# Cross-attention block in raw engine programs: hi/lo split projections, packed score matmuls, software pipeline over (token block, channel group) units

A Trainium2 kernel in raw Bass, reviewed for correctness before it was run.

## The reference

~~~python
import numpy as np
import jax
import jax.numpy as jnp
def _softmax(x, axis=-1):
    return jax.nn.softmax(x, axis=axis)
def _gelu(x):
    return jax.nn.gelu(x, approximate=True)
def _silu(x):
    return jax.nn.silu(x)
def _sigmoid(x):
    return jax.nn.sigmoid(x)
def _layernorm(x, axis=-1, eps=1e-05):
    m = jnp.mean(x, axis=axis, keepdims=True)
    v = jnp.var(x, axis=axis, keepdims=True)
    return (x - m) / jnp.sqrt(v + eps)
def _scatter_add(tgt, idx, src, axis=0):
    return tgt.at[idx].add(src)
def _segment_sum(src, seg, n):
    return jax.ops.segment_sum(src, seg, n)
kernel_name = 'mk_xattn_seq_d1_seqx_r2_015b94'
def setup_inputs(seed: int=0):
    np.random.seed(seed)
    _w = jnp.asarray
    def _rec_inputs():
        import jax
        import jax.numpy as jnp
        _rk = jax.random.key(seed)
        x = -0.0001108 + 0.9999 * jax.random.normal(jax.random.fold_in(_rk, 1), (2, 2048, 640), jnp.float32)
        _lenS = 2048 - jax.random.randint(jax.random.fold_in(_rk, 7), (2,), 0, max(1, 2048 // 4) + 1, jnp.int32)
        _lenS2 = 77 - jax.random.randint(jax.random.fold_in(_rk, 8), (2,), 0, max(1, 77 // 4) + 1, jnp.int32)
        _ctx_2048P = jax.random.normal(jax.random.fold_in(_rk, 11), (2, 16, 1024), jnp.float32)
        _ctx_2048c = jax.random.dirichlet(jax.random.fold_in(_rk, 511), 0.3 * jnp.ones((16,), jnp.float32), (2, 77))
        _ctx_2048t = jnp.einsum('bsk,bkd->bsd', _ctx_2048c, _ctx_2048P)
        _ctx_2048t = _ctx_2048t * jax.lax.rsqrt(jnp.mean(jnp.square(_ctx_2048t)) + 1e-12) * 0.953939
        ctx_2048 = -0.000395056 + 1.00006 * (_ctx_2048t + 0.3 * jax.random.normal(jax.random.fold_in(_rk, 611), (2, 77, 1024), jnp.float32))
        return (x, ctx_2048)
    x, ctx_2048 = _rec_inputs()
    def _L0_xattn_setup():
        import jax, jax.numpy as jnp
        import numpy as np
        NUM_HEADS = 20
        TEXT_LEN = 77
        IP_SCALE = 1.0
        def _attend(q, k, v, sm_scale):
            scores = jnp.einsum('bhsd,bhld->bhsl', q, k) * sm_scale
            probs = jax.nn.softmax(scores, axis=-1)
            return jnp.einsum('bhsl,bhld->bhsd', probs, v)
        def _split_heads(x, h):
            b, s, c = x.shape
            return x.reshape(b, s, h, c // h).transpose(0, 2, 1, 3)
        def _merge_heads(x):
            b, h, s, d = x.shape
            return x.transpose(0, 2, 1, 3).reshape(b, s, h * d)
        key = jax.random.key(seed)
        ks = jax.random.split(key, 8)
        B, S, C, CC, L = (8, 2048, 640, 1024, TEXT_LEN + 4)
        sd_q = 1.0 / np.sqrt(C)
        sd_kv = 1.0 / np.sqrt(CC)
        return {'hidden_states': jax.random.normal(ks[0], (B, S, C), jnp.float32), 'encoder_hidden_states': jax.random.normal(ks[1], (B, L, CC), jnp.float32), 'Wq': jax.random.normal(ks[2], (C, C), jnp.float32) * sd_q, 'Wk': jax.random.normal(ks[3], (C, CC), jnp.float32) * sd_kv, 'Wv': jax.random.normal(ks[4], (C, CC), jnp.float32) * sd_kv, 'Wk_ip': jax.random.normal(ks[5], (C, CC), jnp.float32) * sd_kv, 'Wv_ip': jax.random.normal(ks[6], (C, CC), jnp.float32) * sd_kv, 'Wo': jax.random.normal(ks[7], (C, C), jnp.float32) * sd_q, 'bo': jnp.zeros((C,), jnp.float32)}
    _L0_xattn_all = _L0_xattn_setup()
    _L0_xattn_in = {k: v for k, v in _L0_xattn_all.items() if k in ('Wq', 'Wk', 'Wv', 'Wk_ip', 'Wv_ip', 'Wo', 'bo')}
    del _L0_xattn_all
    return {'x': x, 'ctx_2048': ctx_2048, 'L0_xattn_Wq': _L0_xattn_in['Wq'], 'L0_xattn_Wk': _L0_xattn_in['Wk'], 'L0_xattn_Wv': _L0_xattn_in['Wv'], 'L0_xattn_Wk_ip': _L0_xattn_in['Wk_ip'], 'L0_xattn_Wv_ip': _L0_xattn_in['Wv_ip'], 'L0_xattn_Wo': _L0_xattn_in['Wo'], 'L0_xattn_bo': _L0_xattn_in['bo']}
def reference(x, ctx_2048, L0_xattn_Wq, L0_xattn_Wk, L0_xattn_Wv, L0_xattn_Wk_ip, L0_xattn_Wv_ip, L0_xattn_Wo, L0_xattn_bo):
    import jax
    import jax.numpy as jnp
    def _L0_xattn_ref(hidden_states, encoder_hidden_states, Wq, Wk, Wv, Wk_ip, Wv_ip, Wo, bo):
        import jax, jax.numpy as jnp
        import numpy as np
        NUM_HEADS = 20
        TEXT_LEN = 77
        IP_SCALE = 1.0
        def _attend(q, k, v, sm_scale):
            scores = jnp.einsum('bhsd,bhld->bhsl', q, k) * sm_scale
            probs = jax.nn.softmax(scores, axis=-1)
            return jnp.einsum('bhsl,bhld->bhsd', probs, v)
        def _split_heads(x, h):
            b, s, c = x.shape
            return x.reshape(b, s, h, c // h).transpose(0, 2, 1, 3)
        def _merge_heads(x):
            b, h, s, d = x.shape
            return x.transpose(0, 2, 1, 3).reshape(b, s, h * d)
        residual = hidden_states
        B, S, C = hidden_states.shape
        H = NUM_HEADS
        D = C // H
        sm_scale = 1.0 / jnp.sqrt(jnp.asarray(D, hidden_states.dtype))
        text = encoder_hidden_states[:, :TEXT_LEN, :]
        ip = encoder_hidden_states[:, TEXT_LEN:, :]
        q = _split_heads(hidden_states @ Wq.T, H)
        k = _split_heads(text @ Wk.T, H)
        v = _split_heads(text @ Wv.T, H)
        out_text = _merge_heads(_attend(q, k, v, sm_scale))
        k_ip = _split_heads(ip @ Wk_ip.T, H)
        v_ip = _split_heads(ip @ Wv_ip.T, H)
        out_ip = _merge_heads(_attend(q, k_ip, v_ip, sm_scale))
        out = out_text + IP_SCALE * out_ip
        out = out @ Wo.T + bo
        return out + residual
    x = _L0_xattn_ref(x, ctx_2048, L0_xattn_Wq, L0_xattn_Wk, L0_xattn_Wv, L0_xattn_Wk_ip, L0_xattn_Wv_ip, L0_xattn_Wo, L0_xattn_bo)
    return x
_drawn_inputs = setup_inputs
def setup_inputs(seed=0):
    import zlib
    import numpy as np
    out = dict(_drawn_inputs(seed))
    spreads = {'L0_xattn_bo': (0.0, 0.1)}
    factors = {}
    for name, (base, spread) in spreads.items():
        noise = np.random.default_rng([zlib.crc32(name.encode()), seed]).standard_normal(out[name].shape)
        drawn = base * np.exp(spread * noise) if base else spread * noise
        out[name] = jnp.asarray(drawn.astype(out[name].dtype))
    for name, factor in factors.items():
        out[name] = (out[name] * factor).astype(out[name].dtype)
    return out
~~~

## The kernel

A first version; none has passed the check yet.

The kernel computes text cross-attention with output projection, bias and residual for 8 token blocks of 512. It walks 40 units of (block, group of four heads), and each engine runs its own instruction stream ordered by hand-placed semaphores. Near-fp32 accuracy comes from splitting operands into float32r or fp16 high and low parts. One 97-row contraction yields three score products and subtracts the row maximum, and the value matmuls use four 32-column tiles. Setup staging buffers share SBUF with the attention buffers, and all eight PSUM banks are in use.

~~~python
import numpy as np
from contextlib import ExitStack
import concourse.bass as bass
from concourse import mybir
F32 = mybir.dt.float32
F32R = mybir.dt.float32r
F16 = mybir.dt.float16
ALU = mybir.AluOpType
ACT = mybir.ActivationFunctionType
AX_X = mybir.AxisListType.X
HEADS = 20
P = 128
TB = 512
MM32 = 3
def xattn_kernel(nc, x, ctx, wq, wk, wv, wo, bo, out):
    NB, _, G, _ = x.shape
    C = G * P
    HG = HEADS // G
    D = C // HEADS
    CC = ctx.shape[1]
    BL = ctx.shape[2]
    B = 2
    L = BL // B
    BPB = NB // B
    NU = NB * G
    TT = TB // P
    SCALE = float(D) ** -0.5
    TINY = 1e-30
    RS = 3
    KR = 3 * D + 1
    def split(u):
        return u // G, u % G
    def slot_uses(u):
        t, g = split(u)
        per_block = len([h for h in range(G) if h % RS == g % RS])
        return per_block * t + g // RS + 1
    def slot_before(u):
        g = u % G
        return next(v for v in range(u - 1, u - 2 * G, -1) if v % G % RS == g % RS)
    def out_tiles(s):
        t, g = split(s)
        if not 1 <= t <= NB:
            return []
        return [(t - 1, k) for k in {1: (0, 1), 2: (2, 3), 3: (4,)}.get(g, ())]
    def attn_splits(s):
        t, g = split(s)
        if g == 4 and 0 <= t < NB:
            return [(t, c) for c in (0, 1, 2)]
        if g == 0 and 1 <= t <= NB:
            return [(t - 1, c) for c in (3, 4)]
        return []
    STEPS = range(-2, NU + 5)
    with ExitStack() as stack:
        def sb(name, shape, dt, into=stack):
            return into.enter_context(nc.sbuf_tensor(name, shape, dt))
        def sem(name):
            return stack.enter_context(nc.semaphore(name))
        wq_hi = sb("wq_hi", [P, G, C], F32R)
        wq_lo = sb("wq_lo", [P, G, C], F32R)
        wo_hi = sb("wo_hi", [P, G, C], F32R)
        wo_lo = sb("wo_lo", [P, G, C], F32R)
        k_packed = sb("k_packed", [P, G, HG, BL], F32R)
        k_diag = sb("k_diag", [P, G, B, HG * L], F32R)
        v_hi = sb("v_hi", [L, B, C], F16)
        v_lo = sb("v_lo", [L, B, C], F16)
        v_scale = sb("v_scale", [P, G], F32)
        v_inv = sb("v_inv", [P, G], F32)
        bias = sb("bias", [P, G], F32)
        ident = sb("ident", [P, P], F32)
        ones = sb("ones", [L, D], F16)
        x_f = sb("x_f", [P, G, TB], F32)
        x_hi = sb("x_hi", [P, G, TB], F32R)
        x_lo = sb("x_lo", [P, G, TB], F32R)
        q_hi = sb("q_hi", [P, RS, TB], F32R)
        q_lo = sb("q_lo", [P, RS, TB], F32R)
        q_packed = sb("q_packed", [P, RS, HG, TB], F32R)
        mx = sb("mx", [P, RS, HG, TT], F32)
        mxT = sb("mxT", [HG * TT, RS, P], F32R)
        early = ExitStack()
        stage_a = sb("stage_a", [P, CC, C], F32, early)
        stage_b = sb("stage_b", [P, CC, C], F32, early)
        ctx_sb = sb("ctx_sb", [P, CC, BL], F32, early)
        vT = sb("vT", [P, G, BL], F32, early)
        k_hi = sb("k_hi", [P, G, BL], F32R, early)
        k_lo = sb("k_lo", [P, G, BL], F32R, early)
        early.close()
        p_f = sb("p_f", [L, 2, TB], F32)
        p_hi = sb("p_hi", [L, HG, TB], F16)
        p_lo = sb("p_lo", [L, HG, TB], F16)
        rden = sb("rden", [P, TB], F32)
        attn = sb("attn", [P, G, TB], F32)
        attn_hi = sb("attn_hi", [P, G, TB], F32R)
        attn_lo = sb("attn_lo", [P, G, TB], F32R)
        x_res = sb("x_res", [P, RS, TB], F32)
        out_sb = sb("out_sb", [P, RS, TB], F32)
        def bank(name):
            return stack.enter_context(nc.psum_tensor(name, [P, 512], F32))
        ps_q, ps_o, ps_pv, ps_den = bank("ps_q"), bank("ps_o"), bank("ps_pv"), bank("ps_den")
        ps_s = [bank("ps_s0"), bank("ps_s1")]
        ps_m = [bank("ps_m0"), bank("ps_m1")]
        ps_mT = ps_m[0][0:HG * TT, 512 - P:512]
        wq_in, wk_in, wv_in, wo_in, ctx_in, bias_in = (sem(n) for n in (
            "wq_in", "wk_in", "wv_in", "wo_in", "ctx_in", "bias_in"))
        wq_hi_done, wq_lo_done, wo_hi_done, wo_lo_done = (sem(n) for n in (
            "wq_hi_done", "wq_lo_done", "wo_hi_done", "wo_lo_done"))
        zero_done, const_done, diag_done, kpack_in = (sem(n) for n in ("zero_done", "const_done", "diag_done", "kpack_in"))
        kproj_done, khi_done, klo_done = (sem(n) for n in ("kproj_done", "khi_done", "klo_done"))
        vproj_done, vmax_done, vinv_done, vT_done, vtr_done, vhi_done, vlo_done = (sem(n) for n in (
            "vproj_done", "vmax_done", "vinv_done", "vT_done", "vtr_done", "vhi_done", "vlo_done"))
        x_in, xhi_done, xlo_done = sem("x_in"), sem("xhi_done"), sem("xlo_done")
        q_done, qhi_done, qlo_done = sem("q_done"), sem("qhi_done"), sem("qlo_done")
        pack_in = [sem(f"pack_in{i}") for i in range(RS)]
        PACK = 16 * (3 * HG + 1)
        ms_done, max_done, mT_done, mT_copied = sem("ms_done"), sem("max_done"), sem("mT_done"), sem("mT_copied")
        s_done, pf_done, phi_done = sem("s_done"), sem("pf_done"), sem("phi_done")
        plo_dve, plo_pool = sem("plo_dve"), sem("plo_pool")
        pv_done, rden_done, norm_done = sem("pv_done"), sem("rden_done"), sem("norm_done")
        ahi_done, alo_done = sem("ahi_done"), sem("alo_done")
        o_done, outs_done = sem("o_done"), sem("outs_done")
        res_in = [sem(f"res_in{i}") for i in range(RS)]
        out_in = [sem(f"out_in{i}") for i in range(RS)]
        block = stack.enter_context(nc.Block())
        @block.sync
        def _(sp):
            sp.dma_start(stage_a[:, 0:G, :], wq).then_inc(wq_in, 16)
            sp.dma_start(x_f[:, :, :], x[0]).then_inc(x_in, 16)
            sp.dma_start(ctx_sb[:, :, :], ctx).then_inc(ctx_in, 16)
            sp.dma_start(stage_b[:, :, :], wk).then_inc(wk_in, 16)
            sp.dma_start(bias[:, :], bo).then_inc(bias_in, 16)
            sp.wait_ge(wq_hi_done, G)
            sp.wait_ge(wq_lo_done, G)
            sp.dma_start(stage_a[:, :, :], wv).then_inc(wv_in, 16)
            sp.wait_ge(kproj_done, G)
            sp.dma_start(stage_b[:, 0:G, :], wo).then_inc(wo_in, 16)
            sp.wait_ge(khi_done, G)
            sp.wait_ge(klo_done, G)
            for i in range(HG):
                for row, src in ((0, k_hi), (D, k_hi), (2 * D, k_lo)):
                    sp.dma_start(k_packed[row:row + D, :, i, :].bitcast(F32),
                                 src[D * i:D * (i + 1), :, :].bitcast(F32)).then_inc(kpack_in, 16)
            def load_x(t):
                sp.wait_ge(xhi_done, G * t)
                sp.wait_ge(xlo_done, G * t)
                sp.dma_start(x_f[:, :, :], x[t]).then_inc(x_in, 16)
            def load_max(u):
                t, g = split(u)
                sp.wait_ge(mT_copied, u + 1)
                if slot_before(u) >= 0:
                    sp.wait_ge(s_done, HG * (slot_before(u) + 1))
                sp.dma_start(q_packed[3 * D:KR, g % RS, :, :].bitcast(F32).rearrange("o i (a c) -> o (i a) c", c=P),
                             mxT[:, g % RS, :].bitcast(F32)).then_inc(pack_in[g % RS], 16)
            def pack_q(u):
                t, g = split(u)
                if slot_before(u) >= 0:
                    sp.wait_ge(s_done, HG * (slot_before(u) + 1))
                sp.wait_ge(qhi_done, u + 1)
                for row, src, done in ((0, q_hi, None), (2 * D, q_hi, None), (D, q_lo, qlo_done)):
                    if done is not None:
                        sp.wait_ge(done, u + 1)
                    for i in range(HG):
                        sp.dma_start(q_packed[row:row + D, g % RS, i, :].bitcast(F32),
                                     src[D * i:D * (i + 1), g % RS, :].bitcast(F32)).then_inc(pack_in[g % RS], 16)
            for s in STEPS:
                if 0 <= s + 1 < NU:
                    load_max(s + 1)
                if 0 <= s + 2 < NU:
                    pack_q(s + 2)
                if s % G == 3 and 0 <= s // G + 2 < NB:
                    load_x(s // G + 2)
        @block.gpsimd
        def _(pool):
            nc.gpsimd.memset(k_diag[:, :, :, :].bitcast(F32), 0.0).then_inc(const_done, 1)
            pool.wait_ge(const_done, 1)
            nc.gpsimd.memset(k_packed[3 * D:KR, :, :, :].bitcast(F32), -1.0).then_inc(const_done, 1)
            pool.wait_ge(const_done, 2)
            nc.gpsimd.memset(ones[:, :], 1.0).then_inc(const_done, 1)
            pool.wait_ge(const_done, 3)
            nc.gpsimd.memset(ident[:, :], 0.0).then_inc(zero_done, 1)
            pool.wait_ge(zero_done, 1)
            nc.gpsimd.affine_select(out=ident[:, :], in_=ident[:, :], compare_op=ALU.not_equal, fill=1.0,
                                    base=0, pattern=[[-1, P]], channel_multiplier=1).then_inc(const_done, 1)
            def x_low(t):
                for c in range(G):
                    pool.wait_ge(xhi_done, G * t + c + 1)
                    nc.gpsimd.tensor_tensor(x_lo[:, c, :], x_f[:, c, :], x_hi[:, c, :].bitcast(F32),
                                            ALU.subtract).then_inc(xlo_done, 1)
            x_low(0)
            pool.wait_ge(wo_in, 16)
            for c in range(G):
                pool.wait_ge(wo_hi_done, c + 1)
                nc.gpsimd.tensor_tensor(wo_lo[:, c, :], stage_b[:, c, :], wo_hi[:, c, :].bitcast(F32),
                                        ALU.subtract).then_inc(wo_lo_done, 1)
            for s in STEPS:
                if 0 <= s < NU:
                    for i in (1, 3):
                        pool.wait_ge(phi_done, HG * s + i + 1)
                        pool.wait_ge(pf_done, HG * s + i + 1)
                        if s >= 1:
                            pool.wait_ge(pv_done, s)
                        nc.gpsimd.tensor_tensor(p_lo[:, i, :], p_f[:, i % 2, :], p_hi[:, i, :],
                                                ALU.subtract).then_inc(plo_pool, 1)
                for t, c in attn_splits(s):
                    pool.wait_ge(ahi_done, G * t + c + 1)
                    nc.gpsimd.tensor_tensor(attn_lo[:, c, :], attn[:, c, :], attn_hi[:, c, :].bitcast(F32),
                                            ALU.subtract).then_inc(alo_done, 1)
                if s % G == 3 and 0 <= s // G + 1 < NB:
                    if s < 0:
                        continue
                    x_low(s // G + 1)
        @block.scalar
        def _(act):
            def x_high(t):
                act.wait_ge(x_in, 16 * (t + 1))
                if t >= 1:
                    act.wait_ge(q_done, G * t)
                for c in range(G):
                    nc.scalar.copy(x_hi[:, c, :], x_f[:, c, :]).then_inc(xhi_done, 1)
            act.wait_ge(wq_in, 16)
            for c in range(G):
                nc.scalar.copy(wq_hi[:, c, :], stage_a[:, c, :]).then_inc(wq_hi_done, 1)
            x_high(0)
            def q_high(u):
                t, g = split(u)
                act.wait_ge(q_done, u + 1)
                if slot_before(u) >= 0:
                    act.wait_ge(s_done, HG * (slot_before(u) + 1))
                nc.scalar.copy(q_hi[:, g % RS, :], ps_q[:, :]).then_inc(qhi_done, 1)
            def start_k():
                for g in range(G):
                    act.wait_ge(kproj_done, g + 1)
                    nc.scalar.copy(k_hi[:, g, :], ps_s[g % 2][:, 0:BL]).then_inc(khi_done, 1)
                act.wait_ge(const_done, 1)
                act.wait_ge(khi_done, G)
                for i in range(HG):
                    for b in range(B):
                        rows = slice(D * i, D * (i + 1))
                        nc.scalar.copy(k_diag[rows, :, b, L * i:L * (i + 1)],
                                       k_hi[rows, :, L * b:L * (b + 1)].bitcast(F32)).then_inc(diag_done, 1)
            def start_v():
                for n in range(G * B):
                    act.wait_ge(vtr_done, n + 1)
                    g, b = n // B, n % B
                    nc.scalar.copy(v_hi[:, b, P * g:P * (g + 1)], ps_s[n % 2][0:L, 0:P]).then_inc(vhi_done, 1)
                act.wait_ge(wo_in, 16)
                for c in range(G):
                    nc.scalar.copy(wo_hi[:, c, :], stage_b[:, c, :]).then_inc(wo_hi_done, 1)
            for s in STEPS:
                if s == 0:
                    start_v()
                    act.wait_ge(wo_lo_done, G)
                    act.wait_ge(vlo_done, G * B)
                    act.wait_ge(kpack_in, 16 * 3 * HG)
                for t, c in attn_splits(s):
                    act.wait_ge(norm_done, G * t + c + 1)
                    if t >= 1:
                        act.wait_ge(o_done, G * t)
                    nc.scalar.copy(attn_hi[:, c, :], attn[:, c, :]).then_inc(ahi_done, 1)
                if 0 <= s < NU:
                    for i in range(HG):
                        n = HG * s + i
                        act.wait_ge(s_done, n + 1)
                        if i >= 2 or s >= 1:
                            if i % 2 == 0:
                                act.wait_ge(plo_dve, n // 2)
                            else:
                                act.wait_ge(plo_pool, n // 2)
                        nc.scalar.activation(p_f[:, i % 2, :], ps_s[i % 2][0:L, :], ACT.Exp,
                                             scale=SCALE).then_inc(pf_done, 1)
                        if s >= 1:
                            act.wait_ge(pv_done, s)
                        nc.scalar.activation(p_hi[:, i, :], ps_s[i % 2][0:L, :], ACT.Exp,
                                             scale=SCALE).then_inc(phi_done, 1)
                for t, k in out_tiles(s - 1):
                    act.wait_ge(outs_done, G * t + k + 1)
                    act.dma_start(out[t, k], out_sb[:, k % RS, :]).then_inc(out_in[k % RS], 16)
                if 0 <= s + 1 < NU:
                    g = (s + 1) % G
                    act.wait_ge(mT_done, s + 2)
                    if slot_before(s + 1) >= 0:
                        act.wait_ge(s_done, HG * (slot_before(s + 1) + 1))
                    nc.scalar.copy(mxT[:, g % RS, :], ps_mT).then_inc(mT_copied, 1)
                if s % G == 3 and 0 <= s and s // G + 1 < NB:
                    x_high(s // G + 1)
                if 0 <= s + 2 < NU:
                    q_high(s + 2)
                if s == -2:
                    start_k()
                for t, k in out_tiles(s + 1):
                    n = G * t + k
                    if slot_before(n) >= 0:
                        act.wait_ge(outs_done, slot_before(n) + 1)
                    else:
                        act.wait_ge(phi_done, 1)
                    act.dma_start(x_res[:, k % RS, :], x[t, :, k, :]).then_inc(res_in[k % RS], 16)
            for i in range(RS):
                act.wait_ge(out_in[i], 16 * NB * len([k for k in range(G) if k % RS == i]))
        @block.vector
        def _(dve):
            dve.wait_ge(wq_in, 16)
            for c in range(G):
                dve.wait_ge(wq_hi_done, c + 1)
                nc.vector.tensor_tensor(wq_lo[:, c, :], stage_a[:, c, :], wq_hi[:, c, :].bitcast(F32),
                                        ALU.subtract).then_inc(wq_lo_done, 1)
            def q_low(u):
                t, g = split(u)
                dve.wait_ge(qhi_done, u + 1)
                nc.vector.tensor_tensor(q_lo[:, g % RS, :], ps_q[:, :], q_hi[:, g % RS, :].bitcast(F32),
                                        ALU.subtract).then_inc(qlo_done, 1)
            def start_k():
                for g in range(G):
                    dve.wait_ge(khi_done, g + 1)
                    nc.vector.tensor_tensor(k_lo[:, g, :], ps_s[g % 2][:, 0:BL], k_hi[:, g, :].bitcast(F32),
                                            ALU.subtract).then_inc(klo_done, 1)
            def start_v():
                for g in range(G):
                    dve.wait_ge(vproj_done, g + 1)
                    nc.vector.tensor_reduce(v_scale[:, g:g + 1], ps_s[g % 2][:, 0:BL], AX_X, ALU.max,
                                            apply_absolute_value=True).then_inc(vmax_done, 1)
                    dve.wait_ge(vmax_done, 3 * g + 1)
                    nc.vector.tensor_scalar(v_scale[:, g:g + 1], v_scale[:, g:g + 1], TINY, None,
                                            ALU.max).then_inc(vmax_done, 1)
                    dve.wait_ge(vmax_done, 3 * g + 2)
                    nc.vector.reciprocal(v_inv[:, g:g + 1], v_scale[:, g:g + 1]).then_inc(vmax_done, 1)
                    dve.wait_ge(vmax_done, 3 * g + 3)
                    nc.vector.tensor_scalar(vT[:, g, :], ps_s[g % 2][:, 0:BL], v_inv[:, g:g + 1], None,
                                            ALU.mult).then_inc(vT_done, 1)
                for n in range(G * B):
                    g, b = n // B, n % B
                    dve.wait_ge(vhi_done, n + 1)
                    nc.vector.tensor_tensor(v_lo[:, b, P * g:P * (g + 1)], ps_s[n % 2][0:L, 0:P],
                                            v_hi[:, b, P * g:P * (g + 1)], ALU.subtract).then_inc(vlo_done, 1)
                dve.wait_ge(bias_in, 16)
            for s in STEPS:
                if s == 0:
                    start_v()
                if 0 <= s - 1 < NU:
                    t, g = split(s - 1)
                    dve.wait_ge(pv_done, s)
                    nc.vector.reciprocal(rden[:, :], ps_den[:, :]).then_inc(rden_done, 1)
                    dve.wait_ge(rden_done, s)
                    if t >= 1:
                        dve.wait_ge(ahi_done, G * (t - 1) + g + 1)
                        dve.wait_ge(alo_done, G * (t - 1) + g + 1)
                    nc.vector.scalar_tensor_tensor(attn[:, g, :], ps_pv[:, :], v_scale[:, g:g + 1], rden[:, :],
                                                   ALU.mult, ALU.mult).then_inc(norm_done, 1)
                if 0 <= s < NU:
                    for i in (0, 2):
                        dve.wait_ge(phi_done, HG * s + i + 1)
                        dve.wait_ge(pf_done, HG * s + i + 1)
                        nc.vector.tensor_tensor(p_lo[:, i, :], p_f[:, i % 2, :], p_hi[:, i, :],
                                                ALU.subtract).then_inc(plo_dve, 1)
                if 0 <= s + 1 < NU:
                    g = (s + 1) % G
                    for tt in range(TT):
                        dve.wait_ge(ms_done, TT * (s + 1) + tt + 1)
                        if slot_before(s + 1) >= 0:
                            dve.wait_ge(mT_done, slot_before(s + 1) + 1)
                        nc.vector.tensor_reduce(mx[:, g % RS, :, tt],
                                                ps_m[tt % 2][:, 0:HG * L].rearrange("p (h k) -> p h k", k=L),
                                                AX_X, ALU.max).then_inc(max_done, 1)
                for t, k in out_tiles(s):
                    n = G * t + k
                    dve.wait_ge(o_done, n + 1)
                    dve.wait_ge(res_in[k % RS], 16 * slot_uses(n))
                    if slot_before(n) >= 0:
                        dve.wait_ge(out_in[k % RS], 16 * (slot_uses(n) - 1))
                    nc.vector.scalar_tensor_tensor(out_sb[:, k % RS, :], ps_o[:, :], bias[:, k:k + 1],
                                                   x_res[:, k % RS, :], ALU.add, ALU.add).then_inc(outs_done, 1)
                if 0 <= s + 2 < NU:
                    q_low(s + 2)
                if s == -2:
                    start_k()
        @block.tensor
        def _(pe):
            def project(ps, w_hi, w_lo, a_hi, a_lo, k, ready=None):
                for c in range(G):
                    if ready is not None:
                        ready(c)
                    for n, (w, a) in enumerate(((w_hi, a_hi), (w_lo, a_hi), (w_hi, a_lo))):
                        last = nc.tensor.matmul(ps[:, :], w[:, c, P * k:P * (k + 1)], a[:, c, :],
                                                start=(c == 0 and n == 0), stop=(c == G - 1 and n == MM32 - 1))
                return last
            def project_q(u):
                t, g = split(u)
                def ready(c):
                    if u == 0:
                        pe.wait_ge(wq_hi_done, c + 1)
                        pe.wait_ge(wq_lo_done, c + 1)
                    if g == 0:
                        pe.wait_ge(xhi_done, G * t + c + 1)
                        pe.wait_ge(xlo_done, G * t + c + 1)
                if u >= 1:
                    pe.wait_ge(qlo_done, u)
                project(ps_q, wq_hi, wq_lo, x_hi, x_lo, g, ready).then_inc(q_done, 1)
            def project_ctx(w, ps, g):
                for c in range(CC):
                    last = nc.tensor.matmul(ps[:, 0:BL], w[:, c, P * g:P * (g + 1)], ctx_sb[:, c, :],
                                            start=(c == 0), stop=(c == CC - 1))
                return last
            def start_k():
                pe.wait_ge(wk_in, 16)
                pe.wait_ge(ctx_in, 16)
                for g in range(G):
                    if g >= 2:
                        pe.wait_ge(klo_done, g - 1)
                    project_ctx(stage_b, ps_s[g % 2], g).then_inc(kproj_done, 1)
            def start_v():
                pe.wait_ge(wv_in, 16)
                for g in range(G):
                    if g < 2:
                        pe.wait_ge(klo_done, G)
                    else:
                        pe.wait_ge(vT_done, g - 1)
                    project_ctx(stage_a, ps_s[g % 2], g).then_inc(vproj_done, 1)
                pe.wait_ge(const_done, 4)
                pe.wait_ge(vT_done, G)
                for n in range(G * B):
                    g, b = n // B, n % B
                    if n >= 2:
                        pe.wait_ge(vlo_done, n - 1)
                    nc.tensor.transpose(ps_s[n % 2][0:L, 0:P], vT[:, g, L * b:L * (b + 1)],
                                        ident[:, :]).then_inc(vtr_done, 1)
            def max_scores(u, tt):
                t, g = split(u)
                pe.wait_ge(qhi_done, u + 1)
                if tt >= 2:
                    pe.wait_ge(max_done, TT * u + tt - 1)
                elif u >= 1:
                    pe.wait_ge(max_done, TT * (u - 1) + tt + 3)
                    pe.wait_ge(mT_copied, u)
                nc.tensor.matmul(ps_m[tt % 2][:, 0:HG * L], q_hi[:, g % RS, P * tt:P * (tt + 1)],
                                 k_diag[:, g, t // BPB, :], start=True, stop=True).then_inc(ms_done, 1)
            def transpose_max(u):
                pe.wait_ge(max_done, TT * (u + 1))
                nc.tensor.transpose(ps_mT, mx[:, u % G % RS, :, :].rearrange("p i t -> p (i t)"),
                                    ident[:, :]).then_inc(mT_done, 1)
            def scores(u):
                t, g = split(u)
                b = t // BPB
                pe.wait_ge(pack_in[g % RS], PACK * slot_uses(u))
                for i in range(HG):
                    if i >= 2:
                        pe.wait_ge(phi_done, HG * u + i - 1)
                    elif u >= 1:
                        pe.wait_ge(phi_done, HG * (u - 1) + i + 3)
                    nc.tensor.matmul(ps_s[i % 2][0:L, :], k_packed[0:KR, g, i, L * b:L * (b + 1)],
                                     q_packed[0:KR, g % RS, i, :], start=True, stop=True).then_inc(s_done, 1)
            def values(u):
                t, g = split(u)
                b = t // BPB
                pe.wait_ge(phi_done, HG * (u + 1))
                pe.wait_ge(plo_dve, HG // 2 * (u + 1))
                pe.wait_ge(plo_pool, HG // 2 * (u + 1))
                if u >= 1:
                    pe.wait_ge(norm_done, u)
                for n, (v, p) in enumerate(((v_hi, p_hi), (v_lo, p_hi), (v_hi, p_lo))):
                    for i in range(HG):
                        nc.tensor.matmul(ps_pv[D * i:D * (i + 1), :], v[:, b, P * g + D * i:P * g + D * (i + 1)],
                                         p[:, i, :], start=(n == 0), stop=(n == 2), tile_position=(0, D * i))
                for n, p in enumerate((p_hi, p_lo)):
                    for i in range(HG):
                        last = nc.tensor.matmul(ps_den[D * i:D * (i + 1), :], ones[:, :], p[:, i, :],
                                                start=(n == 0), stop=(n == 1), tile_position=(0, D * i))
                last.then_inc(pv_done, 1)
            def project_out(t, k):
                n = G * t + k
                if k == 0:
                    pe.wait_ge(ahi_done, G * (t + 1))
                    pe.wait_ge(alo_done, G * (t + 1))
                if n >= 1:
                    pe.wait_ge(outs_done, n)
                project(ps_o, wo_hi, wo_lo, attn_hi, attn_lo, k).then_inc(o_done, 1)
            for s in STEPS:
                if s == 0:
                    start_v()
                    pe.wait_ge(vlo_done, G * B)
                if s == 1:
                    pe.wait_ge(wo_lo_done, G)
                if 0 <= s - 1 < NU:
                    values(s - 1)
                if s == 0:
                    pe.wait_ge(kpack_in, 16 * 3 * HG)
                if 0 <= s < NU:
                    scores(s)
                if s == -1:
                    pe.wait_ge(diag_done, HG * B)
                tiles = out_tiles(s)
                if 0 <= s + 1 < NU:
                    max_scores(s + 1, 0)
                    max_scores(s + 1, 1)
                if tiles:
                    project_out(*tiles[0])
                if 0 <= s + 1 < NU:
                    max_scores(s + 1, 2)
                    max_scores(s + 1, 3)
                if 0 <= s + 2 < NU and not tiles[1:]:
                    if not tiles:
                        if 0 <= s + 1 < NU:
                            transpose_max(s + 1)
                        project_q(s + 2)
                    else:
                        transpose_max(s + 1)
                        project_q(s + 2)
                else:
                    if tiles[1:]:
                        project_out(*tiles[1])
                    if 0 <= s + 1 < NU:
                        transpose_max(s + 1)
                    if 0 <= s + 2 < NU:
                        project_q(s + 2)
                if s == -2:
                    start_k()
def kernel(x, ctx_2048, L0_xattn_Wq, L0_xattn_Wk, L0_xattn_Wv, L0_xattn_Wk_ip, L0_xattn_Wv_ip, L0_xattn_Wo,
           L0_xattn_bo):
    import concourse.bacc as bacc
    from concourse.bass_utils import run_bass_kernel_spmd
    Bn, S, C = x.shape
    _, L, CC = ctx_2048.shape
    G = C // P
    NB = Bn * S // TB
    def w_layout(w):
        w = np.asarray(w)
        return np.ascontiguousarray(w.reshape(w.shape[0], -1, P).transpose(2, 1, 0))
    arrays = {
        "x": np.ascontiguousarray(np.asarray(x).reshape(NB, TB, G, P).transpose(0, 3, 2, 1)),
        "ctx": w_layout(np.asarray(ctx_2048).reshape(Bn * L, CC)),
        "wq": w_layout(L0_xattn_Wq),
        "wk": w_layout(L0_xattn_Wk),
        "wv": w_layout(L0_xattn_Wv),
        "wo": w_layout(L0_xattn_Wo),
        "bo": np.ascontiguousarray(np.asarray(L0_xattn_bo).reshape(G, P).T),
    }
    nc = bacc.Bacc("TRN2", target_bir_lowering=False, num_devices=1)
    aps = [nc.dram_tensor(f"in_{n}", a.shape, mybir.dt.from_np(a.dtype), kind="ExternalInput").ap()
           for n, a in arrays.items()]
    out = nc.dram_tensor("out", (NB, G, P, TB), F32, kind="ExternalOutput").ap()
    xattn_kernel(nc, *aps, out)
    r = run_bass_kernel_spmd(nc, [{f"in_{n}": a for n, a in arrays.items()}], core_ids=[0])
    got = r.results[0]["out"]
    return got.transpose(0, 3, 1, 2).reshape(Bn, S, C)
~~~

## The check

The check is the build for the chip, then a run in the instruction-level simulator with its race detector on. The run must end, and the outputs must be finite and agree with the reference within bounds. The ways it can end:

A. it passes
B. a data race: two accesses to the same memory (SBUF, PSUM or DRAM) that nothing orders, a PSUM bank conflict among them
C. a semaphore race: a wait that different increments can meet, or an increment or clear that is not ordered with a wait and can change what the wait sees
D. deadlock or hang: instructions wait on each other for ever, whether the build finds the cycle, the simulator stops, or the run times out
E. NaN or inf turns up in an output or on the way
F. wrong values: finite, but they differ from the reference by more than the check allows
G. a read of memory that was never written or still holds another tile's data, or an access out of bounds
H. the build refuses the kernel: no space, an operand or instruction that the hardware rules do not allow, or a check of the builder such as low-precision accumulation
I. the chip stops the program with an error

## The review, before the run

Sizes: G=5, HG=4, D=32, L=77, NB=8, NU=40, RS=3, KR=97, PACK=208.

**Space.** Permanent buffers take about 150.9 KB per partition, and the late set adds 57.3 KB. The total of about 208.3 KB is under the roughly 212,800 usable bytes. PSUM uses exactly 8 banks. `ps_mT` sits in columns 384..511 of `ps_m0`, past the 308 score columns.

**Aliased staging.**
- `p_f`, `p_hi`, `p_lo` and `rden` overlay `stage_a`. ACT first writes there after `vlo_done >= 10`, so the V projection and transposes are over.
- `attn` and `attn_hi` overlay `wo` in `stage_b`. PE waits `wo_lo_done` at s=1 before `values(0)`, and ACT waits for it at s=0.
- `x_res` and `out_sb` overlay `vT`, `k_hi` and `k_lo`. The first load waits `phi_done >= 1`, which follows `kpack_in >= 192` and `vlo_done`. Safe.

**Three-slot ring.** The slot order is 0 1 2 0 1 per block, so reuse distance is 2, 3 or 5. `slot_before(5)=3`, `slot_before(6)=4` and `slot_before(7)=2` are right. `q_high`, `pack_q`, `load_max` and the `mxT` copy all wait `s_done >= HG*(slot_before+1)`. `scores` itself waited `PACK*slot_uses(u)`, so DMA reads of `q_hi`, `q_lo` and `mxT` are also over. Each use adds 12+1 DMAs, or 208, and no later use can add early.

**PSUM banks.**
- `ps_s`: `phi_done` at `HG*u+i-1` or `HG*(u-1)+i+3` names the previous user of each bank. The `pf` read precedes `phi` on ACT.
- `ps_m`: `max_done` at `4u+tt-1` or `4(u-1)+tt+3` is exact. `mT_copied >= u` protects the transpose corner before `max_scores(u,0)`.
- `ps_q` is freed by `qlo_done`, `ps_o` by `outs_done`, and `ps_pv` and `ps_den` by `norm_done`.
- Four accumulation groups are open in `ps_pv`, one per 32-partition quadrant. The Trainium skill's "PSUM" page clears written bits per bank and quadrant, so the four starts do not disturb each other.

**p buffers.** `plo_dve` and `plo_pool >= n//2` count earlier users of each `p_f` half. `p_hi` waits `pv_done >= s`.

**Deadlock.**
- At s%5==1, PE's second `project_out` needs the first tile's `outs_done`. DVE reaches it after four reductions that PE has already fed.
- At s%5==2, tile 3 needs the store of tile 0. ACT issues that store after its exponentials and before its `mT_done` wait.
- `x_high(1)` at s=3 needs `q_done >= 5`, which PE gives at s=2. `load_x(2)` waits on the same step's splits.
- The tail to s=44 issues the last store. The final `out_in` waits of 256, 256 and 128 match.

**Layout and numerics.**
- Packed rows pair (k_hi,q_hi), (k_hi,q_lo), (k_lo,q_hi) and (-1,max). Row 96 receives 16×128 values in head-then-tile order.
- The shift uses an approximate maximum, but numerator and denominator share it.
- `v_scale` indexes the same channels as `ps_pv`. The host transposes invert correctly. The image-prompt part is empty.

**Least trusted place.** `transpose_max(0)` runs at s=-1 and reads `ident`, while `pe.wait_ge(const_done, 4)` stands only in `start_v` at s=0. What orders it is indirect. `project_q(0)` waits `xlo_done`, raised by Pool instructions that follow the `affine_select`. The skill's "GPSIMD Engine Reference" says an instruction completes only when all eight cores finish, and each core takes instructions in order. That makes `xlo_done` cover `ident`. A detector refusing completion order within Pool would report a race here.

**Second doubt: build rules.**
- `load_max` copies [16,128] into a [1,16,128] view.
- float32r operands are filled by DMA and memset through `.bitcast(F32)`. The DMA casting rule makes the bitcast necessary, but a stricter operand check could object.
- The float32r stationary slice has an odd 77 columns.

No shown rule forbids any of these.

Chances: A 0.60, B 0.11, C 0.04, D 0.04, E 0.01, F 0.05, G 0.03, H 0.11, I 0.01.

Forecast: A.

## The result

The version passed the check.

## Why

One passing run is the only evidence. No earlier try and no run with a part left out is shown, so the reasons below come from the code, and every slip is reasoned, not run.

**Three-slot ring.** The slots in one block run 0 1 2 0 1, so a slot is reused after 2, 3 or 5 units. The arrival count follows this through `return per_block * t + g // RS + 1`. Each use adds 13 DMAs, or 208, and `scores` waits `PACK * slot_uses(u)`.
- Slip: a plain `u // RS + 1` would give 2 for unit 5, whose slot 0 was already filled for units 0 and 3. The wait would be met before its data landed, which is a race. For unit 7 it would give 3 where only two uses exist, so PE would wait for ever.

**Lead against reuse distance.** Projection runs two units ahead, and the shortest reuse distance is also two. In step s ACT has already waited for every `s_done` of unit s before it reaches `q_high(s + 2)`, and `slot_before(s + 2)` is at most s. The explicit `slot_before` wait in `q_high` is therefore met by then.
- Slip: with a lead of three, a distance of two would make ACT wait in step s for all four scores of unit s+1. Heads 2 and 3 of that unit need `phi_done`, which ACT raises only in its next step. That is a deadlock.

**Score banks.** Inside a unit, `pe.wait_ge(phi_done, HG * u + i - 1)` frees the bank that head i-2 used.
- Slip: one less would already be met by the previous unit when i=2. PE could then write `ps_s0` while ACT reads head 0.

**Max banks.** `pe.wait_ge(max_done, TT * u + tt - 1)` does the same for tiles 2 and 3. The transpose corner shares bank `ps_m0`. It is written after `max_done` reaches `TT * (u + 1)`, and `mT_copied` protects it from the next unit's first tile.

**Open accumulation groups.** Four heads accumulate in `ps_pv` at once, each in its own 32 partitions. The Trainium skill's "PSUM — Partial Sum Buffer" clears written bits per bank and quadrant.
- Slip: with two heads in one quadrant at disjoint columns, each with its own start, the second start would clear the first head's bits, and the first head's next matmul would overwrite its partial sum.

**Shared staging.** ACT's first write to `p_f` comes after `act.wait_ge(vlo_done, G * B)`, `act.wait_ge(wo_lo_done, G)` and `act.wait_ge(kpack_in, 16 * 3 * HG)`. The writes to `attn`, `attn_hi`, `attn_lo` and `x_res` all follow from `phi_done` or `pv_done`. All use of the staging data is over by then.

**Identity matrix.** `transpose_max(0)` runs at s=-1, before PE reaches `pe.wait_ge(const_done, 4)`. The order comes from `project_q(0)`, which waits for `xlo_done`; Pool raises it after the `affine_select`.
- Slip: placing `x_low(0)` above the constants would have removed that order.

**Numerics.** The max comes from high parts only, but the same exponentials enter `ps_pv` and `ps_den`, so the shift cancels. The three products leave out low times low, and what rounding the low parts loses is dropped as well.

**Not settled.** No error figure is printed, so the margin to the bounds is unknown. The run does not tell which of several overlapping orders the race detector relied on. It also does not show that every explicit wait is needed.

## On a chip

The pass leaves open the `ident` read at s=-1: the skill's "GPSIMD Engine Reference" says consecutive Pool instructions are no barrier between the eight cores, and that a later instruction's completion covers an earlier one is inferred from each core working in order. Whether float32r splitting and the ScalarE `Exp` table keep the same error margin on silicon is also open; nothing shown measures this kernel there.

## The review in hindsight

The forecast was right. What decided it was replacing the formulas by numbers: the slot order 0 1 2 0 1, `slot_before(6)=4`, 208 per use, and the previous user of each bank behind the `phi_done` and `max_done` counts. The `ident` suspicion was also traced to the order it rests on, by following `project_q(0)` to `xlo_done` and back along Pool's program; the review left open whether the detector accepts completion order within Pool.

The staging list has a gap. It says `attn` and `attn_hi` overlay `wo` in `stage_b`. If both groups are laid out in code order from one base, `attn` spans bytes 14,336 to 24,576 and so also covers the end of `stage_a`. `attn_lo` covers the end of `stage_b` and most of `ctx_sb`, and `x_res` covers the last 832 bytes of `ctx_sb`. None of these was named. They are safe because PE's last reads, of the key weights in `start_k` and of `ctx_sb` and the value weights in `start_v`, come before `vlo_done` reaches 10.

The review also listed waits as the protection without noting that several are doubled. `pe.wait_ge(wo_lo_done, G)` at s=1, for example, is already implied by ACT's wait at s=0 through `phi_done`.

## What to carry to other kernels

When the slot order restarts with each block and the ring length does not divide the number of units in a block, write out the slot sequence and derive both the previous holder and the arrival count from it; here a uniform quotient would go wrong in both directions. Compare the pipeline's lead with the shortest reuse distance. When buffers share memory through a closed allocation stack, compute byte ranges and name the last reader of every old buffer under each new one. Where a constant is read without its own wait, find the later semaphore from the same engine on which the order rests, check what says that its completion covers the earlier write, and treat the place where that instruction stands as part of the synchronisation; a wait on the constant's own semaphore removes the question.
